# A change to a kernel

A Trainium2 kernel in raw Bass. Each change is traced through the code before it is run; then its result is given, and at the end why.

## The inputs

From the reference program:

~~~python
kernel_name = 'mk_recurrent_d2_jaxref_r8_4e01af'
~~~

The reference program's inputs, by name, type and shape:

~~~text
L0_attn_x: float32 [4, 1024, 128]
L0_attn_W_in: float32 [512, 128]
L0_attn_conv_w: float32 [256, 1, 4]
L0_attn_conv_b: float32 [256]
L0_attn_W_x: float32 [32, 256]
L0_attn_W_dt: float32 [256, 256]
L0_attn_b_dt: float32 [256]
L0_attn_A_log: float32 [16]
L0_attn_D_param: float32 [256]
L0_attn_W_out: float32 [128, 256]
L0_attn_ln_g: float32 [256]
L0_attn_ln_b: float32 [256]
L0_ffn_wg: float32 [128, 8]
L0_ffn_W: float32 [8, 128, 128]
L0_ffn_b: float32 [8, 128]
L1_attn_Wq: float32 [128, 128]
L1_attn_bq: float32 [128]
L1_attn_Wk: float32 [128, 128]
L1_attn_bk: float32 [128]
L1_attn_Wv: float32 [128, 128]
L1_attn_bv: float32 [128]
L1_attn_Wo: float32 [128, 128]
L1_attn_bo: float32 [128]
L1_ffn_gate_w: float32 [128, 8]
L1_ffn_w1: float32 [8, 128, 512]
L1_ffn_w2: float32 [8, 512, 128]
~~~

## The kernel

This version passes the check below. Parts that the changes do not touch are left out, as marked.

~~~python
from contextlib import ExitStack
import numpy as np
import concourse.bass as bass
from concourse import mybir
F32 = mybir.dt.float32
BF16 = mybir.dt.bfloat16
I32 = mybir.dt.int32
ALU = mybir.AluOpType
ACT = mybir.ActivationFunctionType
AX_X = mybir.AxisListType.X
P = 128
B, T, D = 4, 1024, 128
NBLK = T // P
HALF = T // 2
# ... lines 15 to 20 left out
H, HD = 16, 8
# ... lines 22 to 24 left out
PARTS = 96
LOWEST = float(np.finfo(np.float32).min)
ONE_BITS = 29
def mixed_layers(nc, t, out):
    with ExitStack() as ctx:
# ... lines 30 to 33 left out
        ps = ctx.enter_context(nc.psum_tensor("ps", [P, 8, HALF], F32))
        def banks(b, n, parts=P):
            return ps[0:parts, b:b + n, :].rearrange("p b c -> p (b c)")
# ... lines 37 to 41 left out
        ident = sb("ident", [P, P])
# ... lines 43 to 105 left out
        cos = sb("cos", [P, T])
        sin = sb("sin", [P, T])
        w_qk = sb("w_qk", [P, 4, P])
        b_qk = sb("b_qk", [P, 5])
        w_v = sb("w_v", [P, P])
        b_v = sb("b_v", [P, P])
        w_o = sb("w_o", [P, P])
        xT = sb("xT", [P, T])
        q_op = sb("q_op", [PARTS, H, T], BF16)
# ... lines 115 to 121 left out
        o_T = sb("o_T", [P, T])
        rsum = sb("rsum", [P, NBLK, HG])
        att = sb("att", [P, NBLK, P])
        attT = sb("attT", [P, T])
        s1T = sb("s1T", [P, T])
        w1 = [sb(f"w1_{i}", [P, HID]) for i in range(2)]
        w2 = [sb(f"w2_{i}", [P, HID // P, D]) for i in range(2)]
        acc_bf = sb("acc_bf", [P, T], BF16)
        silu_bf = sb("silu_bf", [P, T], BF16)
        gpad = sb("gpad", [P, NBLK, PARTS])
        gparts1 = sb("gparts1", [PARTS, T], BF16)
# ... lines 133 to 135 left out
        step = sb("step", [P, B, E], I32)
# ... lines 137 to 140 left out
        flat = [t_[:].rearrange("p h t -> p (h t)") for t_ in big]
        rot = [flat[0][:, j * T:(j + 1) * T] for j in range(2)]
        qk_parts = [f[:, n:n + 3 * T // 2].bitcast(BF16).rearrange("p (j t) -> p j t", j=3)
                    for f, n in ((flat[0], 2 * T), (flat[1], 0))]
        hid = [flat[1][:, 3 * HALF + j * HALF:3 * HALF + (j + 1) * HALF] for j in range(4)]
        weighted = flat[1][:, 7 * HALF:8 * HALF]
# ... lines 147 to 154 stand in the diff
        sems = {}
        def S(name):
            if name not in sems:
                sems[name] = sem(name)
            return sems[name]
        loads = [
            (ident[:], t["ident"]), (before_tok[:], t["before_tok"]), (pick[:], t["pick"]),
# ... lines 162 to 178 left out
        EXP_AHEAD = 5
# ... lines 180 to 184 left out
        def alone(engine):
            engine.sem_inc(S("passed"), 1)
        cols = [slice(c * HALF, (c + 1) * HALF) for c in range(2)]
        block = ctx.enter_context(nc.Block())
        @block.sync
        def _(sp):
            for b in range(B):
                sp.dma_start(x_all[:, b], t["x"][b].rearrange("(k p) d -> p k d", p=P)).then_inc(S("x_loaded"), 16)
            for dst, src in loads:
                sp.dma_start(dst, src).then_inc(S("w_loaded"), 16)
            sp.wait_ge(S("probs_ready"), 2)
            for dst, src in loads1:
                sp.dma_start(dst, src).then_inc(S("w1_loaded"), 16)
            def store_parts(b, i):
# ... lines 199 to 211 stand in the diff
                        part = parts_dram[i, (j // 3, j % 3)[i]].rearrange("(h d) t -> d h t", d=HD)
                        sp.dma_start(op[j * HD:(j + 1) * HD, hh], part[:, hh]).then_inc(S(f"ops_loaded{h0}"), 16)
                store_parts(b, 0)
                sp.wait_ge(S("parts_stored0"), 16 * b + 16)
                load_ops(q_op, 0, 0)
                store_parts(b, 1)
                sp.wait_ge(S("parts_stored1"), 16 * b + 16)
                load_ops(k_op, 1, 0)
                load_ops(q_op, 0, H // 2)
                load_ops(k_op, 1, H // 2)
                with sp.Fori(1, E // 2) as e2:
                    for i in range(2):
                        e = e2 * 2 + i
                        sp.wait_ge(S("hid_used"), 8 * (b * E + e) - 8 + HID_AHEAD)
                        sp.dma_start(w1[i][:], t["w1"][e]).then_inc(S(f"expert_loaded{i}"), 16)
                        sp.dma_start(w2[i][:], t["w2"][e].rearrange("(m p) d -> p m d", p=P)).then_inc(S(f"expert_loaded{i}"), 16)
                sp.wait_ge(S("top_parts_ready"), b + 1)
# ... lines 229 to 236 stand in the diff
            pool.wait_ge(S("w_loaded"), N_LOADS)
            for k in range(TAPS):
                i = nc.gpsimd.tensor_tensor(w_tap[:, k, :], w_in[:, 0:DI], tap_b[:, k, :], ALU.mult)
            i.then_inc(S("taps_ready"), 1)
            pool.sem_inc(S("hc_ready"), 2)
            def times_c(i, n):
# ... lines 243 to 245 left out
                nc.gpsimd.tensor_tensor(hc[i][:, 0, DVE_PART:], hs[i][:, 0, DVE_PART:], c_sb[i][:, DVE_PART:], ALU.mult)
                nc.gpsimd.tensor_tensor(hc[i][:, 1], hs[i][:, 1], c_sb[i][:], ALU.mult).then_inc(S("hc_ready"), 1)
            with pool.Fori(0, B) as b:
                for n, h in enumerate((1, 0)):
                    pool.wait_ge(S("u1_ready"), 2 * b + n + 1)
                    nc.gpsimd.tensor_tensor(hc[0][:, h], hs[1][:, h], dA[0][:, h], ALU.subtract).then_inc(S("lost_ready"), 1)
# ... lines 252 to 254 left out
            with pool.Fori(0, B) as b:
                pool.wait_ge(S("acc_zero"), b + 1)
                alone(pool)
                with pool.Fori(0, E) as e:
                    for c in range(2):
# ... lines 260 to 262 left out
                        nc.gpsimd.tensor_tensor(acc[:, cols[c]], acc[:, cols[c]], weighted, ALU.add).then_inc(S("acc_done"), 1)
        @block.scalar
        def _(act):
# ... lines 266 to 268 left out
            act.sem_inc(S("c_ready"), 1)
            act.wait_ge(S("setup"), 1)
            def norms(n):
                act.wait_ge(S("var_ready"), n + 1)
                A(std[:], mv[:, :, 1], ACT.Sqrt, bias=eps_col[:]).then_inc(S("std_ready"), 1)
                for b in range(B):
                    act.wait_ge(S("xnT_ps"), n * B + b + 1)
                    A(xnT_all[:, b, TAPS - 1:], banks(2 * (b % 3), 2), ACT.Copy).then_inc(S("xnT_ready"), 1)
# ... lines 277 to 282 left out
            def keep_c(i, n):
                act.wait_ge(S("c_ps"), n + 1)
                act.wait_ge(S("hc_ready"), n + 1)
                A(c_sb[i][:], banks(2, 2), ACT.Copy).then_inc(S("c_ready"), 1)
            def front(b):
                act.wait_ge(S("conv_ps"), 2 * b + 1)
                A(xc[:, 0, :], banks(0, 2), ACT.Silu, bias=conv_b[:, 0:1]).then_inc(S("xc_ready"), 1)
                act.wait_ge(S("gateT_ps"), b + 1)
                A(gateT[:], banks(6, 2, E), ACT.Copy)
                A(gparts[:], banks(6, 2, PARTS), ACT.Copy).then_inc(S("part1"), 1)
                act.wait_ge(S("conv_ps"), 2 * b + 2)
                A(xc[:, 1, :], banks(4, 2), ACT.Silu, bias=conv_b[:, 1:2]).then_inc(S("xc_ready"), 1)
                act.wait_ge(S("rest_ready"), 2 * b + 1)
                A(gparts[32:64, :], rest[32:64, :], ACT.Copy)
                A(mid[64:96, :], rest[64:96, :], ACT.Copy).then_inc(S("part2"), 1)
            def middle(b):
                for n, h in enumerate((1, 0)):
                    act.wait_ge(S("dt_ps"), 2 * b + 2)
                    if h == 0:
                        act.wait_ge(S("relu_ready"), 2 * b + 1)
                    A(dt_[:, h, :], banks(2 + 2 * h, 2), ACT.Abs, bias=b_dt[:, h:h + 1]).then_inc(S("abs_ready"), 1)
                for n, h in enumerate((1, 0)):
                    act.wait_ge(S("abs_ready"), 2 * b + n + 1)
                    A(dA[0][:, h], dt_[:, h], ACT.Exp, scale=-1.0).then_inc(S("u_ready"), 1)
                for n, h in enumerate((1, 0)):
                    act.wait_ge(S("u_ready"), 2 * b + n + 1)
                    A(dA[1][:, h], dA[0][:, h], ACT.Ln, bias=1.0).then_inc(S("ln_ready"), 1)
                act.wait_ge(S("bc_ps"), b + 1)
                A(bc[:], banks(0, 2, PARTS), ACT.Copy).then_inc(S("part1"), 1)
                for h in range(NH2):
                    i = A(skip[:, h, :], xc[:, h, :], ACT.Identity, scale=d_par[:, h:h + 1], bias=ln_b[:, h:h + 1])
                i.then_inc(S("skip_ready"), 1)
                act.wait_ge(S("rest_ready"), 2 * b + 2)
                A(bc[32:64, :], rest[32:64, :], ACT.Copy)
                A(mid[64:96, :], rest[64:96, :], ACT.Copy).then_inc(S("part2"), 1)
                act.wait_ge(S("dt_ready"), 2 * b + 2)
                for i in range(2):
                    decay(i, i, b * NS + i)
                act.wait_ge(S("ffn_done"), b * E + E + 2)
                A(s_gT[:], banks(6, 2), ACT.Silu).then_inc(S("s_g_ready"), 1)
                for i in range(2):
                    keep_c(i, b * NS + i)
                with act.Fori(1, NS // 2) as s2:
                    for i in range(2):
                        decay(i, s2 * 2 + i, b * NS + s2 * 2 + i)
                        keep_c(i, b * NS + s2 * 2 + i)
            def tail(b):
                act.wait_ge(S("summed"), b * NS + NS + 2)
                for c in range(2):
                    A(hs[0][:, :, cols[c]], y_ps(c), ACT.Copy).then_inc(S("y_ready"), 1)
                for c in range(2):
                    act.wait_ge(S("yc_ready"), 2 * b + c + 1)
                    A(dA[0][:, :, cols[c]], hs[1][:, :, cols[c]], ACT.Square).then_inc(S("sq_ready"), 1)
                for c in range(2):
                    act.wait_ge(S("yvar_ps"), 2 * b + c + 1)
                    A(c_sb[0][:, cols[c]], ps[:, 2 + c, :], ACT.Ln, bias=eps_col[:]).then_inc(S("lnvar"), 1)
                for c in range(2):
                    act.wait_ge(S("lnvar"), 2 * b + c + 1)
                    A(c_sb[1][:, cols[c]], c_sb[0][:, cols[c]], ACT.Exp, scale=-0.5).then_inc(S("yrstd_ready"), 1)
                for c in range(2):
                    act.wait_ge(S("z_ps"), 2 * b + c + 1)
                    A(zs[:, :, cols[c]], y_ps(c), ACT.Silu).then_inc(S("zs_ready"), 1)
            norms(0)
            front(0)
            with act.Fori(0, B - 1) as b:
                middle(b)
                tail(b)
                front(b + 1)
            middle(B - 1)
            tail(B - 1)
            norms(1)
            act.sem_inc(S("s_half"), HALF_AHEAD)
# ... lines 355 to 372 stand in the diff
                    act.wait_ge(S("top_done"), n - 3 + TOP_AHEAD)
                    A(half_sb[k % 4], ps[:, 3 + k % 2, :], ACT.Copy).then_inc(S("s_half"), 1)
                def expert(n, between):
                    for c in range(2):
                        act.wait_ge(S("gate1_ps"), 2 * n + c + 1)
                        act.wait_ge(S("acc_done"), 2 * n + c + 1)
                        A(gate_sb[c], ps[:, 5 + c, :], ACT.Copy).then_inc(S("gate_sb_ready"), 1)
                        between(c, 0)
                        for q in range(4):
                            u = 8 * n + 4 * c + q
                            act.wait_ge(S("hid_ps"), u + 1)
                            act.wait_ge(S("hid_used"), u - 3 + HID_AHEAD)
# ... lines 385 to 394 stand in the diff
                expert(b * E + 1, nothing)
                with act.Fori(1, E // 2 - 1) as e2:
                    for i in range(2):
                        def halves_between(c, step):
                            for u in ((), range(2), range(2, 6), range(6, 10), range(10, 16))[step]:
# ... lines 400 to 402 left out
                A(top_parts[:, 0, :], ps[:, 0, 0:P], ACT.Copy).then_inc(S("top_part1"), 1)
                act.wait_ge(S("top_rest_ready"), b + 1)
                A(top_parts[:, 1, :], top_rest[:], ACT.Copy).then_inc(S("top_part2"), 1)
                for e in (E - 2, E - 1):
                    expert(b * E + e, nothing)
                def exps(i, m):
                    act.wait_ge(S("pv_done"), m + 1)
                    for j in range(HG):
                        act.wait_ge(S("sT_ps"), m * HG + j + 1)
                        A(big[i][:, j, :], banks(2 * TILE[i * HG + j], 2), ACT.Exp, scale=HD ** -0.5).then_inc(S("exp_done"), 1)
                def keep_o(ng):
                    act.wait_ge(S("pv_done"), ng * 8 + 8 + 2)
                    A(o_T[:], banks(6, 2), ACT.Copy).then_inc(S("o_ready"), 1)
                def exp_group(g, first=False):
# ... lines 417 to 421 left out
                    with act.Fori(1, NBLK // 2) as k2:
                        for i in range(2):
                            exps(i, m0 + k2 * 2 + i)
                act.wait_ge(S("acc_done"), 2 * E * b + 2 * E + 2)
                exp_group(0, first=True)
# ... lines 427 to 439 stand in the diff
            V.memset(eps_col[:], EPS)
            V.memset(ones_bf[:], 1.0)
            V.memset(zeros_bf[:], 0.0)
# ... lines 443 to 446 left out
            V.tensor_scalar(a_neg[:], a_exp[:], -1.0, None, ALU.mult).then_inc(S("setup"), 1)
            dve.sem_inc(S("scanned"), 2)
            dve.sem_inc(S("b_used"), 1)
            dve.sem_inc(S("c_used"), 1)
            dve.sem_inc(S("parts_ready"), 1)
            dve.sem_inc(S("dt_seen"), 1)
            dve.sem_inc(S("x1_ready"), 1)
# ... lines 454 to 474 left out
            def router(n, result):
# ... lines 476 to 479 left out
                V.tensor_tensor(lg[:], logits, over(m8[:], 2, E), ALU.subtract).then_inc(S("lg_ready"), 1)
                dve.wait_ge(S("ex_ready"), n + 1)
                V.tensor_reduce(s8[:], ex[:], AX_X, ALU.add).then_inc(S("s8_ready"), 1)
# ... lines 483 to 485 left out
                V.tensor_tensor(result, ex[:], over(r8[:], 2, E), ALU.mult).then_inc(S("probs_ready"), 1)
                dve.wait_ge(S("probs_ready"), n + 1)
            def second_parts(parts, bank, n):
                dve.wait_ge(S("part1"), n + 1)
                dve.wait_ge(S("parts_ready"), n + 1)
                V.tensor_tensor(rest[:], banks(bank, 2, PARTS), parts[:], ALU.subtract).then_inc(S("rest_ready"), 1)
            def third_parts(parts, n):
                dve.wait_ge(S("rest_ready"), n + 1)
                dve.wait_ge(S("part2"), n + 1)
                V.tensor_tensor(parts[64:96, :], rest[64:96, :], mid[64:96, :], ALU.subtract).then_inc(S("parts_ready"), 1)
            def times_c(i, n):
# ... lines 497 to 499 left out
                V.tensor_tensor(hc[i][:, 0, 0:DVE_PART], hs[i][:, 0, 0:DVE_PART], banks(2, 2)[:, 0:DVE_PART],
                                ALU.mult).then_inc(S("c_used"), 1)
            def scan_step(i, n, first=False):
# ... lines 503 to 505 left out
                V.tensor_tensor(hs[i][:], xc[:], over(banks(0, 2), 1, NH2), ALU.mult).then_inc(S("b_used"), 1)
# ... lines 507 to 511 left out
                V.tensor_tensor_scan(h, dA[i][:].rearrange("p h t -> p (h t)"), h, 0.0,
                                     ALU.mult, ALU.add).then_inc(S("scanned"), 1)
# ... lines 514 to 520 left out
            V.tensor_tensor(eqw[:], eqw[:], over(rank_w[:], 1, B * NBLK), ALU.mult).then_inc(S("eqw_ready"), 1)
# ... lines 522 to 528 left out
            V.scalar_tensor_tensor(kept[:], ps[:, 7, 0:B * NBLK * E].rearrange("p (k e) -> p k e", e=E), float(CAP0),
                                   choice[:], ALU.is_lt, ALU.mult).then_inc(S("kept_ready"), 1)
# ... lines 531 to 533 left out
            def front(b):
                for g in range(3):
                    i = V.tensor_scalar(gate0[:, :, 32 * g:32 * g + E], gates0[:, b], 1.0, None, ALU.mult)
                i.then_inc(S("gate0_ready"), 1)
            def middle(b):
                def expert_in(*experts):
                    for e in experts:
                        dve.wait_ge(S("gate_ps"), b * E + e + 1)
                        dve.wait_ge(S("ffn_done"), b * E + e + 1)
                        V.tensor_tensor(xg[e % 2][:], xnT_all[:, b, TAPS - 1:], banks(2 + 2 * (e % 2), 2),
                                        ALU.mult).then_inc(S("xg_ready"), 1)
                dve.wait_ge(S("dt_ps"), 2 * b + 1)
                for h in range(NH2):
                    if h == 1:
                        dve.wait_ge(S("abs_ready"), 2 * b + 1)
                    V.tensor_scalar(hs[0][:, h, :], banks(2 + 2 * h, 2), b_dt[:, h:h + 1], 0.0, ALU.add,
                                    ALU.max).then_inc(S("relu_ready"), 1)
                for n, h in enumerate((1, 0)):
                    dve.wait_ge(S("u_ready"), 2 * b + n + 1)
                    V.tensor_scalar(hs[1][:, h], dA[0][:, h], 1.0, -1.0, ALU.add, ALU.add).then_inc(S("u1_ready"), 1)
                expert_in(0, 1)
                for n, h in enumerate((1, 0)):
                    dve.wait_ge(S("ln_ready"), 2 * b + n + 1)
                    V.tensor_tensor(hs[0][:, h], hs[0][:, h], dA[1][:, h], ALU.add).then_inc(S("relu_ln_ready"), 1)
                second_parts(bc, 0, 2 * b + 1)
                expert_in(2)
                for n, h in enumerate((1, 0)):
                    dve.wait_ge(S("lost_ready"), 2 * b + n + 1)
                    dve.wait_ge(S("relu_ln_ready"), 2 * b + n + 1)
                    V.tensor_tensor(dt_[:, h], hs[0][:, h], hc[0][:, h], ALU.subtract).then_inc(S("dt_ready"), 1)
                    expert_in(3 + n)
                for i in range(2):
                    V.memset(dA[i][:, :, 0:1], 0.0)
                dve.wait_ge(S("dt_ready"), 2 * b + 2)
                dve.wait_ge(S("skip_ready"), b + 1)
                V.tensor_tensor(xc[:], dt_[:], xc[:], ALU.mult).then_inc(S("dtx_ready"), 1)
                expert_in(5)
                third_parts(bc, 2 * b + 1)
                expert_in(6, 7)
                scan_step(0, b * NS, first=True)
                scan_step(1, b * NS + 1)
                with dve.Fori(1, NS // 2) as s2:
                    for i in range(2):
                        scan_step(i, b * NS + s2 * 2 + i)
                times_c(1, b * NS + NS - 1)
            def tail(b, more):
                if more:
                    front(b + 1)
                for c in range(2):
                    dve.wait_ge(S("ymean_ps"), 2 * b + c + 1)
                    V.tensor_tensor(hs[1][:, :, cols[c]], hs[0][:, :, cols[c]], over(ps[:, c, :], 1, NH2),
                                    ALU.subtract).then_inc(S("yc_ready"), 1)
                for c in range(2):
                    dve.wait_ge(S("yc_ready"), 2 * b + c + 1)
                    dve.wait_ge(S("yrstd_ready"), 2 * b + c + 1)
                    V.tensor_tensor(hc[0][:, :, cols[c]], hs[1][:, :, cols[c]], over(c_sb[1][:, cols[c]], 1, NH2),
                                    ALU.mult).then_inc(S("yn_ready"), 1)
                for c in range(2):
                    dve.wait_ge(S("yn_ready"), 2 * b + c + 1)
                    for h in range(NH2):
                        i = V.scalar_tensor_tensor(hc[1][:, h, cols[c]], hc[0][:, h, cols[c]], ln_g[:, h:h + 1],
                                                   skip[:, h, cols[c]], ALU.mult, ALU.add)
                    i.then_inc(S("yd_ready"), 1)
                for c in range(2):
                    dve.wait_ge(S("yd_ready"), 2 * b + c + 1)
                    dve.wait_ge(S("zs_ready"), 2 * b + c + 1)
                    V.tensor_tensor(hc[0][:, :, cols[c]], hc[1][:, :, cols[c]], zs[:, :, cols[c]], ALU.mult).then_inc(S("mix_ready"), 1)
                if more:
                    second_parts(gparts, 6, 2 * b + 2)
                for c in range(2):
                    dve.wait_ge(S("s0_ps"), 2 * b + c + 1)
                    V.tensor_tensor(c_sb[0][:, cols[c]], s_gT[:, cols[c]], ps[:, 2 + c, :], ALU.mult).then_inc(S("sg_ready"), 1)
                for c in range(2):
                    dve.wait_ge(S("sgT_ps"), 2 * b + c + 1)
                    x_half = x_all[:, b, c * NBLK // 2:(c + 1) * NBLK // 2].rearrange("p k d -> p (k d)")
                    V.tensor_tensor(x_half, x_half, ps[:, c, :], ALU.add).then_inc(S("x1_ready"), 1)
                if more:
                    third_parts(gparts, 2 * b + 2)
# ... lines 612 to 614 left out
            with dve.Fori(0, B - 1) as b:
                middle(b)
                tail(b, True)
            middle(B - 1)
            tail(B - 1, False)
# ... lines 620 to 623 left out
            V.memset(bit[:], 1 << ONE_BITS)
            V.memset(gpad[:], 0.0)
            V.memset(v_grp[:], 0.0).then_inc(S("setup1"), 1)
# ... lines 627 to 632 stand in the diff
            dve.sem_inc(S("thr_step"), 1)
            def by_block(ap):
                return over(ap, 2, NBLK)
            with dve.Fori(0, ONE_BITS + 1) as i:
# ... lines 637 to 641 left out
                V.scalar_tensor_tensor(step[:], ps[:, 0, 0:B * E].rearrange("p (b e) -> p b e", e=E), float(K1), bit[:],
                                       ALU.is_ge, ALU.mult).then_inc(S("step_ready"), 1)
                dve.wait_ge(S("step_ready"), i + 1)
                V.tensor_scalar(bit[:], bit[:], 1, None, ALU.logical_shift_right)
                V.tensor_tensor(thr[:], thr[:], step[:], ALU.bitwise_or).then_inc(S("thr_step"), 1)
# ... lines 647 to 650 left out
            V.tensor_scalar(need[:], ps[:, 0, 0:B * E].rearrange("p (b e) -> p b e", e=E), -1.0, float(K1),
                            ALU.mult, ALU.add).then_inc(S("need_ready"), 1)
# ... lines 653 to 656 left out
            V.tensor_tensor(picked[:], picked[:], at_thr[:], ALU.mult).then_inc(S("need_ready"), 1)
            dve.wait_ge(S("need_ready"), 3)
            V.tensor_tensor(picked[:], picked[:], over_thr[:], ALU.add).then_inc(S("need_ready"), 1)
            dve.wait_ge(S("need_ready"), 4)
# ... lines 661 to 692 stand in the diff
                        n = (b * H + h0 + odd) * NBLK + k
                        dve.wait_ge(S("s_near_ps"), n + 1)
                        dve.wait_ge(S("s_half"), n + 1 + HALF_AHEAD)
# ... lines 696 to 699 left out
                        if k % 2:
                            dve.wait_ge(S("top_done"), n + 1 + TOP_AHEAD)
                            V.tensor_scalar(top[:, bass.ds((h0 + odd) * NBLK + k - 1, 2)], top_run[k // 2 % 2][:, :, HALF - 1],
                                            1.0, None, ALU.mult).then_inc(S("top_out"), 1)
                def weigh(n, c):
                    dve.wait_ge(S("gate_sb_ready"), 2 * n + c + 2)
# ... lines 706 to 723 stand in the diff
                weigh(b * E, 1)
                for c in range(2):
                    weigh(b * E + 1, c)
                with dve.Fori(1, E // 2 - 1) as e2:
# ... lines 728 to 733 left out
                V.tensor_tensor(top_rest[:], ps[:, 0, 0:P], top_parts[:, 0, :], ALU.subtract).then_inc(S("top_rest_ready"), 1)
                dve.wait_ge(S("top_rest_ready"), b + 1)
                dve.wait_ge(S("top_part2"), b + 1)
                V.tensor_tensor(top_parts[:, 2, :], top_rest[:], top_parts[:, 1, :], ALU.subtract).then_inc(S("top_parts_ready"), 1)
# ... lines 738 to 741 left out
                def group_v(g):
                    dve.wait_ge(S("pv_done"), (b * 4 + g) * 8 + 2)
                    V.tensor_scalar(v_grp[:, :, :, 0:HD],
                                    v_tok[:, :, bass.ds(g * HG * HD, HG * HD)].rearrange("p k (j d) -> p k j d", j=HG),
                                    1.0, None, ALU.mult).then_inc(S("v_grp_ready"), 1)
                def divide(g):
                    ng = b * 4 + g
                    dve.wait_ge(S("o_ps"), ng + 1)
                    o = banks(6, 2).rearrange("p (k j c) -> p k j c", k=NBLK, j=HG)
                    V.reciprocal(rsum[:], o[:, :, :, HD]).then_inc(S("rsum_ready"), 1)
                    dve.wait_ge(S("rsum_ready"), ng + 1)
                    V.tensor_tensor(att[:, :, bass.ds(g * HG * HD, HG * HD)].rearrange("p k (j d) -> p k j d", j=HG),
                                    o[:, :, :, 0:HD], over(rsum[:], 3, HD), ALU.mult).then_inc(S("att_ready"), 1)
                group_v(0)
# ... lines 756 to 768 stand in the diff
            pe.wait_ge(S("w_loaded"), N_LOADS)
            pe.wait_ge(S("setup"), 1)
            pe.sem_inc(S("summed"), 2)
            pe.sem_inc(S("ffn_done"), 2)
            def turn(src, bank):
                for k in range(NBLK):
                    i = nc.tensor.transpose(ps[:, bank + k // 4, (k % 4) * P:(k % 4 + 1) * P], src(k), ident[:])
                return i
            def norms(n, wg):
# ... lines 778 to 784 left out
                for b in range(B):
# ... lines 786 to 788 left out
                    turn(lambda k: xn[b % 2][:, k, :], 2 * (b % 3)).then_inc(S("xnT_ps"), 1)
# ... lines 790 to 828 left out
            def middle(b):
# ... lines 830 to 890 left out
            def tail(b, more):
                over_channels(b, hs[0], 0, "y_ready", "ymean_ps")
                z_path(b)
                over_channels(b, dA[0], 2, "sq_ready", "yvar_ps")
                if more:
                    pe.wait_ge(S("yc_ready"), 2 * b + 2)
                    conv(b + 1, 0, 0)
                    conv(b + 1, 0, 1)
                    pe.wait_ge(S("zs_ready"), 2 * b + 2)
                    gates(b + 1)
                    conv(b + 1, 1, 0)
                for c in range(2):
                    pe.wait_ge(S("mix_ready"), 2 * b + c + 1)
                    for k in range(NH2):
                        i = M(ps[:, 2 + c, :], w_out[:, k, :], hc[0][:, k, cols[c]], start=(k == 0), stop=(k == NH2 - 1))
                    i.then_inc(S("s0_ps"), 1)
                if more:
                    conv(b + 1, 1, 1)
                    pe.wait_ge(S("xc_ready"), 2 * b + 3)
                for c in range(2):
                    pe.wait_ge(S("sg_ready"), 2 * b + c + 1)
                    for k in range(NBLK // 2):
                        kk = c * NBLK // 2 + k
                        i = nc.tensor.transpose(ps[:, c, k * P:(k + 1) * P], c_sb[0][:, kk * P:(kk + 1) * P], ident[:])
                    i.then_inc(S("sgT_ps"), 1)
# ... lines 916 to 945 left out
            M(ranks, before_tok[:], at_thr[:], start=True, stop=False, skip_group_check=True)
            for k in range(1, NBLK):
                i = M(ranks[:, :, k:, :], ones_bf[:], at_thr[:, :, 0:NBLK - k, :], start=False, stop=(k == NBLK - 1),
# ... lines 949 to 951 left out
            pe.wait_ge(S("setup1"), 2)
            pe.wait_ge(S("need_ready"), 5)
# ... lines 954 to 970 stand in the diff
                    k = v % NBLK
                    for c, bank, done in ((1, 3 + v % 2, "s_far_ps"), (0, v % 3, "s_near_ps")):
# ... lines 973 to 976 left out
                        M(ps[:, bank, :], q_op[:, h + v // NBLK, k * P:(k + 1) * P], k_op[:, h + v // NBLK, cols[c]],
                          start=True, stop=True).then_inc(S(done), 1)
                def expert(e, i, between):
                    n = b * E + e
                    pe.wait_ge(S(f"expert_loaded{i}"), b * 128 + (e - i) * 16 + 32)
                    for c in range(2):
                        pe.wait_ge(S("hid_ready"), 8 * n + 4 * c + 1)
                        M(ps[:, 5 + c, :], pick[:, e, :], gparts1[:, cols[c]], start=True, stop=True).then_inc(S("gate1_ps"), 1)
# ... lines 985 to 991 left out
                        def down(q):
# ... lines 993 to 995 left out
                            M(ps[:, 7, :], w2[i][:, q, :], hid[q], start=(q == 0), stop=(q == 3)).then_inc(S("hid_used"), 1)
                        for step, (product, q) in enumerate(((up, 0), (up, 1), (down, 0), (up, 2), (down, 1), (up, 3),
                                                             (down, 2), (down, 3))):
                            product(q)
                            between(c, step)
# ... lines 1001 to 1009 stand in the diff
                            m = M(ps[:, k // 4, (k % 4) * P:(k % 4 + 1) * P], xT[:, k * P:(k + 1) * P], w_v[:],
                                  start=True, stop=True)
# ... lines 1012 to 1020 stand in the diff
                pe.wait_ge(S("v_ready"), b + 1)
                alone(pe)
                with pe.Fori(1, E // 2 - 1) as e2:
                    pe.wait_ge(S(f"ops_loaded{H // 2}"), 16 * 18 * (b + e2 - 1) + 1)
                    for i in range(2):
                        def scores_between(c, step):
                            for u in range(2):
                                score(e2 * 8 - 8, i * 32 + c * 16 + step * 2 + u)
                        expert(e2 * 2 + i, i, scores_between)
                pe.wait_ge(S("top_out"), (b + 1) * P // 2 + 2)
                nc.tensor.transpose(ps[:, 0, 0:P], top[:], ident[:]).then_inc(S("top_ps"), 1)
# ... lines 1032 to 1034 left out
                def scores(g, k):
                    i = k % 2
                    for j in range(HG):
                        n = ((b * 4 + g) * 8 + k) * HG + j
                        pe.wait_ge(S("exp_done"), n + 1 - LAG[i * HG + j] + EXP_AHEAD)
# ... lines 1040 to 1043 left out
                def sum_values(g, k):
                    pe.wait_ge(S("exp_done"), ((b * 4 + g) * 8 + k) * HG + HG + EXP_AHEAD)
# ... lines 1046 to 1049 left out
                    m.then_inc(S("pv_done"), 1)
                def turn_o(g):
                    pe.wait_ge(S("o_ready"), b * 4 + g + 1)
                    turn(lambda k: o_T[:, k * P:(k + 1) * P], 6).then_inc(S("o_ps"), 1)
                    pe.wait_ge(S("att_ready"), b * 4 + g + 1)
                def score_group(g, first=False):
# ... lines 1056 to 1059 left out
                    if not first:
                        turn_o(g - 1)
                    pe.wait_ge(S("v_grp_ready"), b * 4 + g + 1)
                    for c in range(2):
                        M(ps[:, 6 + c, :], zeros_bf[:, 0:P], zeros_bf[:], start=True, stop=False, skip_group_check=True)
                    sum_values(g, 0)
                    for k in range(2, NBLK):
                        scores(g, k)
                        sum_values(g, k - 1)
                score_group(0, first=True)
# ... lines 1070 to 1084 stand in the diff
    angle = np.tile(np.concatenate([angle, angle]), (H, 1)).astype(np.float32)
    sign = np.where(np.arange(P) % 2 == 0, -1.0, 1.0).astype(np.float32)[:, None]
    return {"cos": np.cos(angle), "sin": sign * np.sin(angle)}
def host_constants():
    i = np.arange(P)
    bf = mybir.dt.np(BF16)
    pick = np.zeros((PARTS, 2 * NS, P), np.float32)
# ... lines 1092 to 1144 left out
~~~

## The check

Each version is built for the chip and then run in the instruction-level simulator with its race detector on. The run must end, and the outputs must be finite and agree with the reference within bounds. A version can fail by a data race, a semaphore race, a deadlock, NaN or inf, wrong values, a read of memory that it has not written, or a refusal by the build. The simulator fills memory that was never written with NaN and refuses most reads of bytes that still belong to an earlier tile.

## Change 1, to the kernel above

~~~diff
--- before.py
+++ after.py
@@ -147,8 +147,8 @@
         top_run = [flat[0][:, j * T:(j + 1) * T].rearrange("p (k t) -> p k t", k=2) for j in range(2)]
         half_sb = [flat[0][:, 2 * T + j * HALF:2 * T + (j + 1) * HALF] for j in range(4)]
         gate_sb = [o_T[:, j * HALF:(j + 1) * HALF] for j in range(2)]
-        grest = s1T[0:PARTS, :]
-        gmid = att[0:PARTS].rearrange("p k c -> p (k c)").bitcast(BF16)[:, 0:T]
+        grest = flat[1][0:PARTS, 3 * HALF:5 * HALF]
+        gmid = acc_bf[0:PARTS]
         acc = attT
         parts_dram = nc.dram_tensor("parts_dram", (2, 3, P, T), BF16, kind="Internal").ap()
         top_dram = nc.dram_tensor("top_dram", (3, H * NBLK, P), BF16, kind="Internal").ap()
@@ -199,13 +199,14 @@
                 sp.wait_ge(S("qk_parts_ready"), 2 * b + i + 1)
                 sp.dma_start(parts_dram[i].rearrange("j p t -> p j t"), qk_parts[i]).then_inc(S(f"parts_stored{i}"), 16)
             sp.sem_inc(S(f"ops_loaded{H // 2}"), 1)
-            with sp.Fori(0, B) as b:
-                sp.wait_ge(S("pv_done"), b * 32 + 2)
-                sp.dma_start(q_op[72:75], t["q_tail"][0:3]).then_inc(S("ops_loaded0"), 16)
+            def first_weights(b):
                 for e in range(2):
                     sp.wait_ge(S("hid_used"), 8 * (b * E + e) - 8 + HID_AHEAD)
                     sp.dma_start(w1[e][:], t["w1"][e]).then_inc(S(f"expert_loaded{e}"), 16)
                     sp.dma_start(w2[e][:], t["w2"][e].rearrange("(m p) d -> p m d", p=P)).then_inc(S(f"expert_loaded{e}"), 16)
+            def sequence(b, more):
+                sp.wait_ge(S("pv_done"), b * 32 + 2)
+                sp.dma_start(q_op[72:75], t["q_tail"][0:3]).then_inc(S("ops_loaded0"), 16)
                 def load_ops(op, i, h0):
                     hh = slice(h0, h0 + H // 2)
                     for j in range(9):
@@ -229,8 +230,14 @@
                 sp.dma_start(top_dram.rearrange("j r q -> r j q"), top_parts[:]).then_inc(S("top_stored"), 16)
                 sp.wait_ge(S("top_stored"), 16 * b + 16)
                 sp.dma_start(q_op[72:75], top_dram.rearrange("j (h k) q -> j h (k q)", h=H)).then_inc(S("top_loaded"), 16)
-                sp.wait_ge(S("out_ready"), b + 1)
+                if more:
+                    first_weights(b + 1)
+                sp.wait_ge(S("out_ready"), b + 2)
                 sp.dma_start(out[b].rearrange("(k p) d -> p k d", p=P), x_all[:, b]).then_inc(S("stored"), 16)
+            first_weights(0)
+            with sp.Fori(0, B - 1) as b:
+                sequence(b, True)
+            sequence(B - 1, False)
             sp.wait_ge(S("stored"), 16 * B)
         @block.gpsimd
         def _(pool):
@@ -355,18 +362,20 @@
             act.sem_inc(S("hid_ready"), 2)
             act.sem_inc(S("gate_sb_ready"), 1)
             act.wait_ge(S("w1_loaded"), N_LOADS1)
-            with act.Fori(0, B) as b:
+            def first_gates(b):
                 act.wait_ge(S("gpadT_ps"), b + 1)
-                A(gparts1[:], banks(5, 2, PARTS), ACT.Copy).then_inc(S("gpart1"), 1)
+                A(gparts1[:], banks(4, 2, PARTS), ACT.Copy).then_inc(S("gpart1"), 1)
+            def second_gates(b):
                 act.wait_ge(S("grest_ready"), b + 1)
                 A(gparts1[32:64, :], grest[32:64, :], ACT.Copy)
                 A(gmid[64:96, :], grest[64:96, :], ACT.Copy).then_inc(S("gpart2"), 1)
-                def first_part(i):
-                    act.wait_ge(S("rot_ready"), 2 * b + i + 1)
-                    A(qk_parts[i][:, 0, :], rot[0], ACT.Copy).then_inc(S("qk_part1"), 1)
-                def second_part(i):
-                    act.wait_ge(S("qk_rest"), 2 * b + i + 1)
-                    A(qk_parts[i][:, 1, :], rot[1], ACT.Copy).then_inc(S("qk_part2"), 1)
+            def first_part(b, i):
+                act.wait_ge(S("rot_ready"), 2 * b + i + 1)
+                A(qk_parts[i][:, 0, :], rot[0], ACT.Copy).then_inc(S("qk_part1"), 1)
+            def second_part(b, i):
+                act.wait_ge(S("qk_rest"), 2 * b + i + 1)
+                A(qk_parts[i][:, 1, :], rot[1], ACT.Copy).then_inc(S("qk_part2"), 1)
+            def middle(b):
                 def half_out(h, k):
                     n = (b * H + h) * NBLK + k
                     act.wait_ge(S("s_far_ps"), n + 1)
@@ -385,10 +394,10 @@
                             A(hid[q], ps[:, 5 + (c + 1 + q) % 2, :], ACT.Gelu_apprx_tanh).then_inc(S("hid_ready"), 1)
                             between(c, q + 1)
                 def qk_between(c, step):
-                    if step == 0:
-                        first_part(c)
-                    if step == 1:
-                        second_part(c)
+                    if c == 0 and step == 1:
+                        first_part(b, 1)
+                    if c == 0 and step == 3:
+                        second_part(b, 1)
                 def nothing(c, step):
                     pass
                 expert(b * E, qk_between)
@@ -427,13 +436,31 @@
                 with act.Fori(1, H // HG) as g:
                     exp_group(g)
                 keep_o(b * 4 + 3)
+            def tail(b, more):
+                if more:
+                    first_gates(b + 1)
                 A(acc_bf[:], acc[:], ACT.Copy).then_inc(S("acc_bf_ready"), 1)
                 act.wait_ge(S("acc_bf_ready"), b + 1)
                 A(silu_bf[:], acc_bf[:], ACT.Silu).then_inc(S("silu_ready"), 1)
                 act.wait_ge(S("attT_ps"), b + 1)
-                A(attT[:], banks(0, 2), ACT.Copy).then_inc(S("attT_ready"), 1)
+                A(attT[:], banks(6, 2), ACT.Copy).then_inc(S("attT_ready"), 1)
+                if more:
+                    act.wait_ge(S("silu_ready"), b + 1)
+                    second_gates(b + 1)
+                    first_part(b + 1, 0)
                 act.wait_ge(S("s1_ps"), b + 1)
-                A(s1T[:], banks(2, 2), ACT.Identity, bias=b_qk[:, 4:5]).then_inc(S("s1_ready"), 1)
+                A(s1T[:], banks(4, 2), ACT.Identity, bias=b_qk[:, 4:5]).then_inc(S("s1_ready"), 1)
+                if more:
+                    second_part(b + 1, 0)
+            first_gates(0)
+            second_gates(0)
+            first_part(0, 0)
+            second_part(0, 0)
+            with act.Fori(0, B - 1) as b:
+                middle(b)
+                tail(b, True)
+            middle(B - 1)
+            tail(B - 1, False)
         @block.vector
         def _(dve):
             V = nc.vector
@@ -627,6 +654,7 @@
             dve.wait_ge(S("setup1"), 1)
             V.memset(v_grp[:, :, :, HD:HD + 1], 1.0).then_inc(S("setup1"), 1)
             dve.sem_inc(S("top_done"), TOP_AHEAD)
+            dve.sem_inc(S("out_ready"), 1)
             dve.sem_inc(S("weighted_ready"), 1)
             dve.sem_inc(S("top_out"), 2)
             dve.sem_inc(S("acc_done"), 2)
@@ -661,32 +689,38 @@
             V.tensor_tensor(gate1[:], picked[:], probs[:], ALU.mult).then_inc(S("need_ready"), 1)
             dve.wait_ge(S("need_ready"), 5)
             dve.wait_ge(S("w1_loaded"), N_LOADS1)
-            with dve.Fori(0, B) as b:
+            def front(b):
                 V.tensor_scalar(xT[:], xnT_all[:, b, TAPS - 1:], 1.0, None, ALU.mult).then_inc(S("xT_ready"), 1)
                 for i in range(3):
                     j = V.tensor_scalar(gpad[:, :, 32 * i:32 * i + E], gate1[:, b], 1.0, None, ALU.mult)
                 j.then_inc(S("gpad_ready"), 1)
+            def rest_gates(b):
+                dve.wait_ge(S("gpart1"), b + 1)
+                V.tensor_tensor(grest, banks(4, 2, PARTS), gparts1[:], ALU.subtract).then_inc(S("grest_ready"), 1)
+            def third_gates(b):
+                dve.wait_ge(S("grest_ready"), b + 1)
+                dve.wait_ge(S("gpart2"), b + 1)
+                V.tensor_tensor(gparts1[64:96, :], grest[64:96, :], gmid[64:96, :], ALU.subtract).then_inc(S("gparts1_ready"), 1)
+            def rotary(b, i):
+                if i == 1:
+                    dve.wait_ge(S("qk_parts_ready"), 2 * b + 1)
+                dve.wait_ge(S("qk_ps"), 2 * b + i + 1)
+                V.scalar_tensor_tensor(rot[0], banks(0, 2), b_qk[:, 2 * i:2 * i + 1], cos[:], ALU.add, ALU.mult)
+                V.scalar_tensor_tensor(rot[1], banks(2, 2), b_qk[:, 2 * i + 1:2 * i + 2], sin[:],
+                                       ALU.add, ALU.mult).then_inc(S("halves_ready"), 1)
+            def rotary_sum(b, i):
+                dve.wait_ge(S("halves_ready"), 2 * b + i + 1)
+                V.tensor_tensor(rot[0], rot[0], rot[1], ALU.add).then_inc(S("rot_ready"), 1)
+            def remainder(b, i):
+                dve.wait_ge(S("rot_ready"), 2 * b + i + 1)
+                dve.wait_ge(S("qk_part1"), 2 * b + i + 1)
+                V.tensor_tensor(rot[1], rot[0], qk_parts[i][:, 0, :], ALU.subtract).then_inc(S("qk_rest"), 1)
+            def third_part(b, i):
+                dve.wait_ge(S("qk_rest"), 2 * b + i + 1)
+                dve.wait_ge(S("qk_part2"), 2 * b + i + 1)
+                V.tensor_tensor(qk_parts[i][:, 2, :], rot[1], qk_parts[i][:, 1, :], ALU.subtract).then_inc(S("qk_parts_ready"), 1)
+            def middle(b):
                 V.memset(acc[:], 0.0).then_inc(S("acc_zero"), 1)
-                dve.wait_ge(S("gpart1"), b + 1)
-                V.tensor_tensor(grest, banks(5, 2, PARTS), gparts1[:], ALU.subtract).then_inc(S("grest_ready"), 1)
-                def rotary(i):
-                    if i == 1:
-                        dve.wait_ge(S("qk_parts_ready"), 2 * b + 1)
-                    dve.wait_ge(S("qk_ps"), 2 * b + i + 1)
-                    V.scalar_tensor_tensor(rot[0], banks(0, 2), b_qk[:, 2 * i:2 * i + 1], cos[:], ALU.add, ALU.mult)
-                    V.scalar_tensor_tensor(rot[1], banks(2, 2), b_qk[:, 2 * i + 1:2 * i + 2], sin[:],
-                                           ALU.add, ALU.mult).then_inc(S("halves_ready"), 1)
-                def rotary_sum(i):
-                    dve.wait_ge(S("halves_ready"), 2 * b + i + 1)
-                    V.tensor_tensor(rot[0], rot[0], rot[1], ALU.add).then_inc(S("rot_ready"), 1)
-                def remainder(i):
-                    dve.wait_ge(S("rot_ready"), 2 * b + i + 1)
-                    dve.wait_ge(S("qk_part1"), 2 * b + i + 1)
-                    V.tensor_tensor(rot[1], rot[0], qk_parts[i][:, 0, :], ALU.subtract).then_inc(S("qk_rest"), 1)
-                def third_part(i):
-                    dve.wait_ge(S("qk_rest"), 2 * b + i + 1)
-                    dve.wait_ge(S("qk_part2"), 2 * b + i + 1)
-                    V.tensor_tensor(qk_parts[i][:, 2, :], rot[1], qk_parts[i][:, 1, :], ALU.subtract).then_inc(S("qk_parts_ready"), 1)
                 def head_tops(h):
                     odd, h0 = h
                     for k in range(NBLK):
@@ -706,18 +740,11 @@
                     dve.wait_ge(S("hid_used"), 8 * n + 4 * c + 4 + HID_AHEAD)
                     dve.wait_ge(S("acc_done"), 2 * n + c + 2)
                     V.tensor_tensor(weighted, ps[:, 7, :], gate_sb[c], ALU.mult).then_inc(S("weighted_ready"), 1)
-                rotary(0)
-                dve.wait_ge(S("grest_ready"), b + 1)
-                dve.wait_ge(S("gpart2"), b + 1)
-                V.tensor_tensor(gparts1[64:96, :], grest[64:96, :], gmid[64:96, :], ALU.subtract).then_inc(S("gparts1_ready"), 1)
-                rotary_sum(0)
-                remainder(0)
-                third_part(0)
-                rotary(1)
-                rotary_sum(1)
+                rotary(b, 1)
+                rotary_sum(b, 1)
                 weigh(b * E, 0)
-                remainder(1)
-                third_part(1)
+                remainder(b, 1)
+                third_part(b, 1)
                 dve.wait_ge(S("v_ps"), b + 1)
                 V.tensor_tensor(v_tok[:], banks(0, 2).rearrange("p (k c) -> p k c", k=NBLK), over(b_v[:], 1, NBLK),
                                 ALU.add).then_inc(S("v_ready"), 1)
@@ -756,13 +783,36 @@
                 with dve.Fori(1, H // HG) as g:
                     group_v(g)
                     divide(g - 1)
+                return divide
+            def tail(b, more, divide):
+                if more:
+                    front(b + 1)
                 divide(3)
+                if more:
+                    rest_gates(b + 1)
+                    rotary(b + 1, 0)
+                    third_gates(b + 1)
+                    rotary_sum(b + 1, 0)
                 dve.wait_ge(S("silu_ready"), b + 1)
                 dve.wait_ge(S("s1_ready"), b + 1)
                 V.tensor_tensor(o_T[:], s1T[:], silu_bf[:], ALU.mult).then_inc(S("sg1_ready"), 1)
+                if more:
+                    remainder(b + 1, 0)
                 dve.wait_ge(S("sg1_ps"), b + 1)
                 xb = x_all[:, b].rearrange("p k d -> p (k d)")
-                V.tensor_tensor(xb, xb, banks(0, 2), ALU.add).then_inc(S("out_ready"), 1)
+                V.tensor_tensor(xb, xb, banks(6, 2), ALU.add).then_inc(S("out_ready"), 1)
+                if more:
+                    third_part(b + 1, 0)
+            front(0)
+            rest_gates(0)
+            rotary(0, 0)
+            third_gates(0)
+            rotary_sum(0, 0)
+            remainder(0, 0)
+            third_part(0, 0)
+            with dve.Fori(0, B - 1) as b:
+                tail(b, True, middle(b))
+            tail(B - 1, False, middle(B - 1))
         @block.tensor
         def _(pe):
             M = nc.tensor.matmul
@@ -954,17 +1004,21 @@
             pe.sem_inc(S("pv_done"), 2)
             pe.sem_inc(S("exp_done"), EXP_AHEAD)
             pe.sem_inc(S("hid_used"), HID_AHEAD)
-            with pe.Fori(0, B) as b:
+            def project(b, i, j):
+                for c in range(2):
+                    m = M(ps[:, 2 * j + c, :], w_qk[:, 2 * i + j, :], xT[:, cols[c]], start=True, stop=True)
+                if j == 1:
+                    m.then_inc(S("qk_ps"), 1)
+            def front_gates(b):
                 pe.wait_ge(S("gpad_ready"), b + 1)
                 for k in range(NBLK):
-                    m = nc.tensor.transpose(ps[0:PARTS, 5 + k // 4, (k % 4) * P:(k % 4 + 1) * P], gpad[:, k, :], ident[:])
+                    m = nc.tensor.transpose(ps[0:PARTS, 4 + k // 4, (k % 4) * P:(k % 4 + 1) * P], gpad[:, k, :], ident[:])
                 m.then_inc(S("gpadT_ps"), 1)
+            def front_q(b):
                 pe.wait_ge(S("xT_ready"), b + 1)
-                def project(i, j):
-                    for c in range(2):
-                        m = M(ps[:, 2 * j + c, :], w_qk[:, 2 * i + j, :], xT[:, cols[c]], start=True, stop=True)
-                    if j == 1:
-                        m.then_inc(S("qk_ps"), 1)
+                for j in range(2):
+                    project(b, 0, j)
+            def middle(b):
                 def score(h, v):
                     n = (b * H + h) * NBLK + v
                     lag = 1 if v == 0 else 3
@@ -1001,9 +1055,9 @@
                 def projections_between(c, step):
                     if c == 0 and step == 1:
                         pe.wait_ge(S("halves_ready"), 2 * b + 1)
-                        project(1, 0)
+                        project(b, 1, 0)
                     if c == 0 and step == 2:
-                        project(1, 1)
+                        project(b, 1, 1)
                     if c == 1 and step == 0:
                         pe.wait_ge(S("halves_ready"), 2 * b + 2)
                         for k in range(NBLK):
@@ -1012,9 +1066,8 @@
                         m.then_inc(S("v_ps"), 1)
                 def nothing(c, step):
                     pass
-                for j in range(2):
-                    project(0, j)
                 pe.wait_ge(S("gparts1_ready"), b + 1)
+                pe.wait_ge(S("out_ready"), b + 1)
                 expert(0, 0, projections_between)
                 expert(1, 1, nothing)
                 pe.wait_ge(S("ops_loaded0"), 16 * 19 * (b + 1))
@@ -1070,15 +1123,27 @@
                 with pe.Fori(1, H // HG) as g:
                     score_group(g)
                 sum_values(H // HG - 1, NBLK - 1)
+                return turn_o
+            def tail(b, more, turn_o):
+                if more:
+                    front_gates(b + 1)
                 turn_o(H // HG - 1)
-                pe.wait_ge(S("exp_done"), (b + 1) * P + EXP_AHEAD)
-                turn(lambda k: att[:, k, :], 0).then_inc(S("attT_ps"), 1)
+                if more:
+                    front_q(b + 1)
+                turn(lambda k: att[:, k, :], 6).then_inc(S("attT_ps"), 1)
                 pe.wait_ge(S("attT_ready"), b + 1)
-                for c in range(2):
-                    m = M(ps[:, 2 + c, :], w_o[:], attT[:, cols[c]], start=True, stop=True)
+                if more:
+                    pe.wait_ge(S("grest_ready"), b + 2)
+                for c in range(2):
+                    m = M(ps[:, 4 + c, :], w_o[:], attT[:, cols[c]], start=True, stop=True)
                 m.then_inc(S("s1_ps"), 1)
                 pe.wait_ge(S("sg1_ready"), b + 1)
-                turn(lambda k: o_T[:, k * P:(k + 1) * P], 0).then_inc(S("sg1_ps"), 1)
+                turn(lambda k: o_T[:, k * P:(k + 1) * P], 6).then_inc(S("sg1_ps"), 1)
+            front_gates(0)
+            front_q(0)
+            with pe.Fori(0, B - 1) as b:
+                tail(b, True, middle(b))
+            tail(B - 1, False, middle(B - 1))
 def rotary_tables():
     inv = (np.float32(1.0) / np.float32(10000.0) ** (np.arange(0, HD, 2, dtype=np.float32) / np.float32(HD)))
     angle = np.arange(T, dtype=np.float32)[None, :] * inv[:, None].astype(np.float32)
~~~

### Trace

1. The hunks, in the diff's order.
   - Aliases: `grest` moves from `s1T` to `flat[1]` columns 1536:2560, and `gmid` from `att` to `acc_bf`.
   - SP: the first two experts' loads become `first_weights`, issued one sequence ahead. The store waits for `out_ready` at `b + 2`.
   - ACT: the gate copies move to banks 4-5. `first_part` and `second_part` take `b`, and part 0 moves to a prologue or the previous tail. `qk_between` now does part 1 at `c == 0`, steps 1 and 3. The tail reads attT from banks 6-7 and s1 from banks 4-5.
   - DVE: `out_ready` gets a first increment, and `front`, `rest_gates`, `rotary(…, 0)` and the rest are hoisted into the previous tail. `middle` keeps `rotary(b, 1)`, `rotary_sum`, `weigh`, `remainder`, `third_part`.
   - PE: gate transposes go to banks 4-5, the Q projection is hoisted, an `exp_done` wait is removed, waits on `out_ready` and `grest_ready` are added, and the tail uses banks 4-7.

2. Aliases. Does `grest` overlap live data? `hid[0]` and `hid[1]` cover 1536:2560, exactly those columns, while `qk_parts[1]` covers 0:1536. The next `hid` write needs `hid_ps`. PE reaches that only after `pe.wait_ge(S("gparts1_ready"), b + 1)`, which follows the last `grest` reads on DVE and, through `gpart2`, on ACT. For the hoisted write, `rest_gates(b + 1)` waits for `gpart1`, hence for `gpadT_ps`, which PE issues after its last `sum_values` read of `big`. The Trainium skill states that matmuls complete in program order, so `big` is free. `gmid` is written after `act.wait_ge(S("silu_ready"), b + 1)`, when `acc_bf` has been read. Both close.

3. The removed wait `exp_done >= (b + 1) * P + EXP_AHEAD`. With HG = 4 (H // HG gives four groups and 8 blocks of 4 scores make 128), the last `sum_values(3, 7)` waits for ((4b + 3) * 8 + 7) * 4 + 4 + 5 = 128b + 133. The removed wait was 128(b + 1) + 5, the same number. Banks 0-5 are therefore evacuated before `front_gates(b + 1)`.

4. `out_ready`. It starts at 1 by DVE's `sem_inc`, and sequence b's add brings it to b + 2. SP waits for b + 2 and PE's `middle(b)` for b + 1, meaning that the previous sequence's read of banks 6-7 is over. All increments come from DVE, and the counts agree.

5. Tail banks and order, b = 0. PE: gates to 4-5, `turn_o` to 6-7 with the wait on `att_ready`, Q to 0-3, att to 6-7, then s1 to 4-5 after `grest_ready >= 2`. That value is sequence 1's grest, so banks 4-5 have been read by both ACT and DVE. sg1 goes to 6-7 after `attT_ready` and `sg1_ready`. No overlap is seen.
   For blocking: ACT's `second_gates(1)` needs `rest_gates(1)`, which needs only `gpart1` and DVE's earlier `divide(3)`. `third_gates(1)` needs `gpart2`, after attT, which PE supplies. ACT's `first_part(1, 0)` needs `rot_ready >= 3`, which DVE posts before it waits for `s1_ready`. `second_part(1, 0)` comes after s1, and `remainder(1, 0)` after sg1. The tail makes progress.

6. Prologue. DVE `front(0)`, `rest_gates(0)`, `rotary(0, 0)`, `third_gates(0)`, `rotary_sum`, `remainder`, `third_part` pair with ACT's `first_gates`, `second_gates`, `first_part`, `second_part` in an order that each side can satisfy. After it, `qk_parts_ready` has advanced for i = 0.

7. ACT's moved steps in expert 0, b = 0, n = 0, c = 0. `between(c, 0)` follows the gate copy, and `between(c, q + 1)` follows GELU q. So step 1 comes after GELU 0 and step 3 after GELU 2, before GELU 3.
   Can step 1 block? `first_part(0, 1)` needs `rot_ready >= 2`, hence `qk_ps >= 2`, hence `project(b, 1, 1)`. PE issues that after products `(up, 0), (up, 1), (down, 0)`. `down 0` needs only GELU 0, already issued. `project(b, 1, 0)` waits for `halves_ready >= 1`, posted in the prologue. DVE then runs `rotary(b, 1)` and `rotary_sum(b, 1)`. Step 1 passes.

8. Step 3: `second_part(0, 1)` executes `act.wait_ge(S("qk_rest"), 2 * b + i + 1)`, value 2. Who posts the second increment? Only `remainder(b, 1)` on DVE. DVE's order in `middle` is:
   `rotary_sum(b, 1)`
   `weigh(b * E, 0)`
   `remainder(b, 1)`.
   So what does `weigh(0, 0)` need? `gate_sb_ready >= 2` is met: an initial 1 plus the c = 0 copy. `acc_done >= 2` is met by DVE's initial 2. `hid_used >= 8 * n + 4 * c + 4 + HID_AHEAD` is 4 + HID_AHEAD. PE starts it at HID_AHEAD and each `down(q)` adds one, so all four downs of c = 0 are required.

9. Can `down(3)` run while ACT waits? It multiplies `hid[3]`, which only GELU 3 writes: `A(hid[q], …).then_inc(S("hid_ready"), 1)`. ACT issues that after `between(0, 3)` returns. The wait inside `down` is among left-out lines, but its product reads `hid[3]` and `weigh` wants the finished sum, so an order behind GELU 3 is needed for correct data. The cycle is: ACT waits for `qk_rest` 2; DVE's `remainder` stands behind `weigh`; `weigh` waits for the fourth `hid_used`; PE's `down(3)` waits for GELU 3; GELU 3 stands behind ACT's wait. The Trainium skill states that each engine has its own instruction stream and that the ScalarE and VectorE queues are strict FIFO, so neither later instruction can overtake.

10. The old placement compared: part 1's steps were at c = 1, steps 0 and 1, after all four GELUs of c = 0, so `weigh(…, 0)` could finish and `remainder(1)` follow. The move to c = 0 step 3 puts the wait one GELU too early for DVE's unchanged order. No other increment of `qk_rest` exists in the printed lines: sequence 0 part 0 gives 1, and the next could come only from the blocked DVE.

11. Weighing. The aliases, banks and `out_ready` counts close, and no race was found ahead of this point. The cycle of steps 8 and 9 arises in the first expert of the first sequence, on every schedule, before any output is stored. The forecast is that ACT, DVE and PE stop waiting on each other.

Verdict before the run: it deadlocks (chance of passing: 3 in 100).

### Result

The version deadlocked.

~~~text
DeadlockException: Deadlock detected!
simulate(): machine quiescent with 16 timeline(s) still parked — deadlock:
  Core 0: DVE waits for PE, PE waits for ACT, ACT waits for DVE.
  The program has branches, so an instruction said to be still to come may never run.
  Core 0: DVE is stuck at I-3338 (EventSemaphore, just before kernel.py:742): hid_used (Sem105) is 19 and must be >= 20. PE I-6239 (Matmult, kernel.py:1050) adds 1 on each pass of its loop, and PE is stuck in that loop at I-6257; 95 more instructions would add to it.
  Core 0: PE is stuck at I-6257 (Matmult, kernel.py:1050): hid_ready (Sem165) is 5 and must be >= 6. ACT I-708 (Activation, kernel.py:394) adds 1 on each pass of its loop, and ACT is stuck in that loop at I-730; 95 more instructions would add to it.
  Core 0: ACT is stuck at I-730 (Activation, kernel.py:377): qk_rest (Sem173) is 1 and must be >= 2. DVE I-3342 (TensorTensor, kernel.py:717) would add 1, but comes 3 instructions after I-3338, where DVE is stuck; 2 more instructions would add to it.
  Core 0: SP is stuck at I-122 (DMACopy, kernel.py:200): qk_parts_ready (Sem110) is 1 and must be >= 
~~~

## Trying a fix

Steps 8 and 9 found it: DVE's `hid_used` 19 of 20 is `weigh(b * E, 0)`, PE's `hid_ready` 5 of 6 the fourth GELU, ACT's `qk_rest` 1 of 2 `remainder(b, 1)`. Posting the remainder before weighing keeps ACT's earlier steps. SP's line is cut.

~~~diff
--- before.py
+++ after.py
@@ -743,6 +743,6 @@
                 rotary(b, 1)
                 rotary_sum(b, 1)
+                remainder(b, 1)
                 weigh(b * E, 0)
-                remainder(b, 1)
                 third_part(b, 1)
                 dve.wait_ge(S("v_ps"), b + 1)
~~~

`remainder(b, 1)` needs only `rot_ready` and the `qk_part1` that ACT posts after GELU 0, so ACT can pass step 3 and issue GELU 3. `weigh` then gets its fourth `hid_used`. Counts do not change, and `rot` and `qk_parts[1]` share no columns with `hid` or `weighted`. The new risk is small; the larger one is a race in the hoisted tail that the deadlock hid, though its printed waits appear to close. Chance of passing: 88 in 100.

The patched version passed the check.

The run confirms that with `remainder(b, 1)` ahead of `weigh(b * E, 0)` the kernel ends and agrees with the reference; the patched version was not run on a chip. The patch cures the cycle and adds no wait. Only the order of DVE's two calls is given up: `weigh` now stands behind `remainder`. Another cure, not run, is to move `second_part(b, 1)` behind GELU 3, to `c == 0`, step 4, or to `c == 1`, step 0; either would take back part of the change.

## Why change 1 failed

The deciding rule comes from the code and the Trainium skill's pages together: each engine has its own stream, and the ACT and DVE queues are strict FIFO, so a wait also holds everything behind it. In the original kernel the same DVE order was safe because ACT ran part 1 at `c == 1`, after all four GELUs of `c == 0`. A chip should therefore hang too (not run).

The trace in hindsight. The forecast was right. Steps 8 and 9 decided it and hold. Step 9 rested on a left-out wait inside `down(q)`, inferred from the read of `hid[3]`; the message settles it, with PE stuck on `hid_ready`. Step 3 took HG as 4 from the loop arithmetic, its definition being left out; both sides come to 128b + 133. The trace named no second fault, and the pass of the patched version agrees with its closing of the aliases, banks and `out_ready` counts.

To carry over. When a wait is moved earlier within one engine's stream, list what its poster must first get through in its own order, and check that none of that needs, directly or through another engine, an instruction now standing behind the moved wait.
